# A change to a kernel

A Trainium2 kernel in raw Bass. Each change is traced through the code before it is run; then its result is given, and at the end why.

## The inputs

From the reference program:

~~~python
kernel_name = 'mk_gnn_preln_d4_gnn_r8_9f9e7b'
~~~

The reference program's inputs, by name, type and shape:

~~~text
x: float32 [512, 512]
src: int32 [16384]
dst: int32 [16384]
L0_gnn_Wq: float32 [512, 512]
L0_gnn_bq: float32 [512]
L0_gnn_Wk: float32 [512, 512]
L0_gnn_bk: float32 [512]
L0_gnn_Wv: float32 [512, 512]
L0_gnn_bv: float32 [512]
L0_gnn_Wo: float32 [512, 512]
L0_gnn_bo: float32 [512]
L0_gnn_W1: float32 [512, 1024]
L0_gnn_b1: float32 [1024]
L0_gnn_W2: float32 [1024, 512]
L0_gnn_b2: float32 [512]
L0_gnn_g1: float32 [512]
L0_gnn_be1: float32 [512]
L0_gnn_g2: float32 [512]
L0_gnn_be2: float32 [512]
L1_gnn_wc: float32 [512, 512]
L1_gnn_wn: float32 [512, 512]
L1_gnn_bias: float32 [512]
L2_gnn_gate_W: float32 [512, 4]
L2_gnn_gate_b: float32 [4]
L2_gnn_Wl: float32 [4, 2, 512, 512]
L2_gnn_bl: float32 [4, 2, 512]
L2_gnn_Wr: float32 [4, 2, 512, 512]
L3_gnn_W: float32 [512, 512]
L3_gnn_b: float32 [512]
~~~

## The kernel

This version passes the check below. Parts that the changes do not touch are left out, as marked.

~~~python
from contextlib import ExitStack
import numpy as np
import concourse.bass as bass
from concourse import mybir
from concourse.alu_op_type import AluOpType as ALU
ACT = mybir.ActivationFunctionType
F32 = mybir.dt.float32
F32R = mybir.dt.float32r
F16 = mybir.dt.float16
BF16 = mybir.dt.bfloat16
I32 = mybir.dt.int32
AX_X = mybir.AxisListType.X
P = 128
EPS = 1e-5
TOP_K = 2
def build(nc, d, out):
    N, D = d["x"].shape
    E = d["src"].shape[0]
    NT = N // P
    DT = D // P
    FT = 2 * D // P
    CH = E // P
    HEADS = 8
# ... lines 24 to 27 left out
    HN = N // 2
    STEPS = 2 * NT
    DIRECT = 2
    HALF = N // 2
    DIGIT = 3
    ONE = 127 - 9
# ... lines 34 to 38 left out
    FAR = 2.0 ** 100
# ... lines 40 to 48 left out
    MAT = NT * D * 4
# ... lines 50 to 54 left out
    x_sb = place("x_sb", [P, NT, D], F32, rX)
    h_sb = place("h_sb", [P, NT, D], F32, rH)
# ... lines 57 to 64 left out
    ct_hi = place("ct_hi", [P, NT, N], F32R, rCT)
# ... lines 66 to 71 left out
    half_sum = place("half_sum", [P, HEADS // 2, HN], F32, rQK + 3 * MAT)
# ... lines 73 to 90 left out
    no_edge = place("no_edge", [P, NT, N], BF16, rM)
# ... lines 92 to 98 left out
    edge_i = place("edge_i", [P, 2, CH], I32, rEP + MAT)
    edge_f = place("edge_f", [P, 2, CH], F32, rEP + MAT + 1024)
    part_no = place("part_no", [P, 2, CH], I32, rEP + MAT + 1024)
    inner = place("inner", [P, 2, CH], I32, rEP + MAT + 2048)
    edge_m = place("edge_m", [P, 2, CH], F32, rEP + MAT + 3072)
    edge_w = place("edge_w", [P, CH], F32, rEP + MAT + 4096)
    iota_n = place("iota_n", [P, N], F16, rEP + MAT + 4608)
    packed = place("packed", [P, HALF], I32, rEP + MAT + 5632)
    inner_dst = place("inner_dst", [P, CH], F16, rEP + MAT + 6656)
    checked = place("checked", [P, 2], F32, rEP + MAT + 7680)
    slow_flag = place("slow_flag", [P, 1], I32, rEP + MAT + 7712)
    distance = place("distance", [P, ACT_CHUNKS, P], F16, rEP + 2 * MAT)
    zeros = place("zeros", [P, N], F16, rEP)
    digits = place("digits", [P, NT, N], I32, rEP + 2 * MAT)
# ... lines 113 to 138 left out
    in_deg, inv_in, isd, deg_1 = (node_cols[:, i, :] for i in range(4))
# ... lines 140 to 152 left out
    ident = place("ident", [P, P], F32, region(P * 4))
    m_bf = place("m_bf", [P, HN], BF16, rBL)
    neg_ident = place("neg_ident", [P, P], BF16, rBL + HN * 2)
    s_bf = place("s_bf", [P, HEADS, HN], BF16, rM + NT * N * 2)
# ... lines 157 to 159 left out
    def matrix(a, rows=slice(0, D), cols=slice(0, D)):
        return a[rows, cols].rearrange("(t p) n -> p t n", p=P)
    w1, w2 = d["L0_gnn_W1"], d["L0_gnn_W2"]
    units = [matrix(w1, cols=slice(j * D, (j + 1) * D)) for j in range(2)]
    units += [matrix(w2, rows=slice(j * D, (j + 1) * D)) for j in range(2)]
# ... lines 165 to 176 left out
    LN0, LN1, LN2, LN3, LN4, LN5 = range(6)
    ln_order = [(LN0, t) for t in range(NT)] + [(LN1, t) for t in range(NT)]
    ln_order += [(LN2, 0)] + [x for t in range(1, NT) for x in ((LN2, t), (LN3, t - 1))] + [(LN3, NT - 1)]
    ln_order += [(k, t) for k in (LN4, LN5) for t in range(NT)]
    def ln_no(k, t):
        return ln_order.index((k, t)) + 1
    out_order = [(k, t) for k in (LN0, LN3, LN4, LN5) for t in range(NT)]
# ... lines 184 to 193 left out
    with ctx:
        ps = ctx.enter_context(nc.psum_tensor("ps", [P, 8, 512], F32))
        def sem(name):
            return ctx.enter_context(nc.semaphore(name))
        x_in = [sem(f"x_in{t}") for t in range(NT)]
        edges_in = sem("edges_in")
# ... lines 200 to 206 left out
        consts = sem("consts")
        neg_made = sem("neg_made")
        onehot = sem("onehot")
        onehot_act = sem("onehot_act")
# ... lines 211 to 213 left out
        ct_hi_made = sem("ct_hi_made")
        total_ask = sem("total_ask")
        total_done = sem("total_done")
        flag_made = sem("flag_made")
        all_onehot = sem("all_onehot")
        all_used = sem("all_used")
        all_copied = sem("all_copied")
# ... lines 221 to 226 stand in the diff
        ln_var = sem("ln_var")
        ln_rstd = sem("ln_rstd")
        ln_scale = sem("ln_scale")
# ... lines 230 to 238 left out
        zero_made = sem("zero_made")
# ... lines 240 to 242 left out
        exp_done, prob_done = sem("exp_done"), sem("prob_done")
# ... lines 244 to 300 left out
        def probabilities(engine, i, heads):
            e = e_bufs[i % E_BUFS][:, heads]
            return engine.tensor_tensor(e, e, rsum[:, i % 2:i % 2 + 1, :].to_broadcast(list(e.shape)), ALU.mult)
        @block.sync
        def _(sp):
            for t in range(NT):
                sp.dma_start(x_sb[:, t, :], d["x"][t * P:(t + 1) * P, :]).then_inc(x_in[t], 16)
# ... lines 308 to 338 left out
            for u, src in enumerate(units):
# ... lines 340 to 348 left out
            for t in range(NT):
                sp.wait_ge(x4_made, t + 1)
                sp.dma_start(out[t * P:(t + 1) * P, :], x_sb[:, t, :]).then_inc(stored, 16)
# ... lines 352 to 363 stand in the diff
            gp.wait_ge(consts, 4)
            def split_lo(u):
                gp.wait_ge(hi_made, u + 1)
                gp.wait_ge(*(w_spent[u - 2] if u >= 2 else (wo_done, NT)))
                s = u % 2
                gp.tensor_tensor(w_lo[s][:, 0:2], stage[s][:, 0:2], f32(w_hi[s][:, 0:2]), ALU.subtract)
                gp.tensor_tensor(w_lo[s][:, 2:4], stage[s][:, 2:4], f32(w_hi[s][:, 2:4]), ALU.subtract)\
                  .then_inc(lo_made, 1)
            def split_lo_tile(u, k):
                if k == 0:
                    gp.wait_ge(hi_made, u + 1)
                s = u % 2
                ins = gp.tensor_tensor(w_lo[s][:, k], stage[s][:, k], f32(w_hi[s][:, k]), ALU.subtract)
                if k == DT - 1:
                    ins.then_inc(lo_made, 1)
            def rstd_of(k):
                for t in range(NT):
                    power(ln_no(k, t))
            def power(n):
                gp.wait_ge(ln_var, n)
                gp.tensor_tensor(rstd[:, n - 1:n], vareps[:, n - 1:n], half_neg, ALU.pow).then_inc(ln_rstd, 1)
            def add_row(i, t, target, done):
                slot = rows_in[i][1]
                if t == 0:
# ... lines 388 to 397 stand in the diff
            split_lo_tile(W1A, DT - 1)
            for i in range(DIRECT, STEPS):
                e = e_bufs[i % E_BUFS]
                gp.wait_ge(exp_done, 2 * i + 1)
                gp.wait_ge(sums_made, i)
                gp.tensor_tensor(pool_sum[:], e[:, 0:2], e[:, 2:4], ALU.add).then_inc(pool_half, 1)
            gp.wait_ge(sums_made, STEPS)
            add_row(BO, 1, h_sb, bo_added)
            gp.wait_ge(prob_done, 2 * STEPS)
            add_row(BO, 2, h_sb, bo_added)
            add_row(BO, 3, h_sb, bo_added)
            rstd_of(LN1)
            gp.wait_ge(h_ready, NT)
            split_lo(W1B)
            gp.memset(ones[:], 1.0).then_inc(ones_made, 1)
            gp.wait_ge(pow_ask, 1)
            gp.tensor_tensor(isd[:], deg_1[:], half_neg.to_broadcast([P, NT]), ALU.pow).then_inc(pow_made, 1)
            gp.wait_ge(tr_done, tr_no(T1, NT - 1))
            add_row(B2, 0, h_sb, b2_added)
            split_lo(W2A)
            for t in range(1, NT):
                add_row(B2, t, h_sb, b2_added)
            split_lo(W2B)
            for t in range(NT):
                add_row(BETA2, t, x_sb, be2_added)
            split_lo(WN)
            for k, t in ln_order[2 * NT:4 * NT]:
                power(ln_no(k, t))
            split_lo(WC)
            for t in range(NT):
                gp.wait_ge(ln_out, ln_out_no(LN3, t))
                add_row(BIAS1, t, x_sb, bias1_added)
            split_lo(FIRST_EXPERT)
            rstd_of(LN4)
            gp.wait_ge(tr_lo, split_no(T4, NT - 1))
            for u in range(FIRST_EXPERT + 1, W_LAST + 1):
                split_lo(u)
            rstd_of(LN5)
        @block.scalar
        def _(act):
            def split_hi(u):
                act.wait_ge(stage_in[u % 2], 16 * (u // 2 + 1))
                act.wait_ge(*(w_spent[u - 2] if u >= 2 else ((q_done, DT), (k_done, DT))[u]))
                nc.scalar.activation(w_hi[u % 2][:], stage[u % 2][:], ACT.Copy).then_inc(hi_made, 1)
            def normalise(k, t, dst, src, func):
                n = ln_no(k, t)
                act.wait_ge(ln_scale, ln_out_no(k, t))
                nc.scalar.activation(dst[:, t, :], src[:, t, :], func, scale=rstd[:, n - 1:n],
                                     bias=shift[:, n - 1:n]).then_inc(ln_out, 1)
            def transposed_hi(k, bank, only=None):
                for t in range(NT) if only is None else [only]:
                    act.wait_ge(tr_done, tr_no(k, t))
                    place_of = wo_bank(t) if k == T1 else bank + t
                    nc.scalar.activation(T_hi[:, :, t * P:(t + 1) * P],
                                         ps[:, place_of, :].rearrange("p (k n) -> p k n", k=DT),
# ... lines 453 to 460 stand in the diff
                    if first >= RING:
                        act.wait_ge(onehot_used, g + (first - RING) // UN + 1)
                    act.wait_ge(onehot_act, turn + 1)
                    for s in range(ACT_CHUNKS):
                        c = g * UN + (first + UN - ACT_CHUNKS + s)
                        last = nc.scalar.activation(distance[:, s, :], iota_n[:, 0:P], ACT.Abs, scale=-1.0,
                                                    bias=edge_m[:, 1, bass.ds(c, 1)])
                    last.then_inc(distance_made, 1)
                    act.wait_ge(distance_made, turn + 1)
# ... lines 470 to 479 stand in the diff
            packed_one_hots(RING, RING)
            for j in range(PAIRS):
                act.wait_ge(q_done, j + 1)
# ... lines 483 to 486 left out
            for j in range(PAIRS):
                act.wait_ge(k_done, j + 1)
                nc.scalar.activation(k_sb[:, j, :], ps[:, k_bank(j), :], ACT.Identity, bias=bk[:, j:j + 1])\
# ... lines 490 to 496 stand in the diff
                        act.wait_ge(pv_done, 2 * (i - E_BUFS) + g + 1)
                    act.wait_ge(centred, 2 * i + g + 1)
                    heads = e_bufs[i % E_BUFS][:, g * HEADS // 2:(g + 1) * HEADS // 2]
                    nc.scalar.activation(heads.rearrange("p (w b) n -> p w b n", w=2), group_scores(i, g), ACT.Exp,
                                         scale=SCALE).then_inc(exp_done, 1)
            def attended_out(half):
                act.wait_ge(pv_done, 2 * NT * (half + 1))
                nc.scalar.activation(att_sb[:, :, half * HN:(half + 1) * HN], attended(), ACT.Copy)\
                  .then_inc(att_made, 1)
            def coarse_scores(i, g):
# ... lines 507 to 509 left out
                heads = s_bf[:, g * HEADS // 2:(g + 1) * HEADS // 2]
                nc.scalar.activation(heads.rearrange("p (w b) n -> p w b n", w=2), group_scores(i, g), ACT.Copy)\
                  .then_inc(coarse_made, 1)
            coarse_scores(0, 0)
            for i in range(STEPS):
# ... lines 515 to 517 left out
                if DIRECT <= i + 1 < STEPS:
# ... lines 519 to 521 left out
                if i + 2 < STEPS:
# ... lines 523 to 526 left out
            for n, s in enumerate(C_ROWS):
                act.wait_ge(c_tr, n + 1)
                nc.scalar.activation(c_hi[:, s, :], ps[:, s, :], ACT.Copy).then_inc(c_hi_made, 1)
# ... lines 530 to 532 left out
            for j in range(FT):
# ... lines 534 to 536 left out
                nc.scalar.activation(ff_hi[:, j, :], ps[:, j, :], ACT.Relu, bias=b1[:, j:j + 1])\
# ... lines 538 to 541 left out
            nc.scalar.activation(reach_2[:], ps[:, 7, 0:2 * NT].rearrange("p (t w) -> p t w", t=NT), ACT.Copy)\
              .then_inc(reach_out, 1)
            for t in range(NT):
                normalise(LN3, t, h_sb, x_sb, ACT.Relu)
# ... lines 546 to 548 left out
            for t in range(NT):
                act.wait_ge(beta_done, t + 1)
                nc.scalar.activation(R_hi[:, t, :], ps[:, t, :], ACT.Copy).then_inc(beta_hi_made, 1)
            split_hi(FIRST_EXPERT)
            split_hi(FIRST_EXPERT + 1)
            for t in range(NT):
                normalise(LN4, t, h_sb, x_sb, ACT.Relu)
                act.wait_ge(ln_out, ln_out_no(LN4, t))
                nc.scalar.activation(R4_hi[:, t, :], h_sb[:, t, :], ACT.Copy).then_inc(hr_hi_made, 1)
# ... lines 558 to 560 left out
            for j in range(DT):
                act.wait_ge(agg_sum, j + 1)
                nc.scalar.activation(agg_hi[:, j, :], tmp[:, j, :], ACT.Copy).then_inc(agg_hi_made, 1)
                if j == 0:
                    act.wait_ge(gate_rows_done, 1)
                    nc.scalar.activation(gate_rows[0:2 * EXPERTS, :], ps[0:2 * EXPERTS, 3, :], ACT.Copy)\
# ... lines 567 to 569 left out
            for e in range(EXPERTS):
                u = FIRST_EXPERT + 4 * e
                split_hi(u + 2)
                for j in range(DT):
                    act.wait_ge(hid_done, DT * e + j + 1)
                    nc.scalar.activation(hid_hi[:, j, :], ps[:, j, :], ACT.Relu, bias=bl0[:, e, j:j + 1])\
                      .then_inc(hid_hi_made, 1)
                split_hi(u + 3)
                for t in range(NT):
                    act.wait_ge(z_done, NT * e + t + 1)
                    nc.scalar.activation(z_hi[:, t, :], ps[:, 4 + t, :], ACT.Copy).then_inc(z_hi_made, 1)
                split_hi(u + 4)
                if e == 0:
                    nc.scalar.activation(loop_hi[:], f32(c_hi[:]), ACT.Copy).then_inc(loop_copied, 1)
                if e == EXPERTS - 1:
                    act.wait_ge(bl_in[e % 2], 16 * (e // 2 + 1))
                    for t in range(NT):
                        act.wait_ge(x3_made, NT * e)
                        nc.scalar.activation(part[:, t, :], row_bl[e % 2][:], ACT.Copy, scale=gate[:, t, e:e + 1])                          .then_inc(bl_gated, 1)
                    break
                for t in range(NT):
                    act.wait_ge(own_made, NT * e + t + 1)
                    nc.scalar.activation(part[:, t, :], part[:, t, :], ACT.Copy, scale=gate[:, t, e:e + 1])\
# ... lines 593 to 596 left out
            act.wait_ge(row_in[b3_slot], 16 * (1 + sum(s == b3_slot for _, s in rows_in[:B3])))
            for t in range(NT):
                nc.scalar.activation(tmp[:, t, :], row[b3_slot][:], ACT.Copy, scale=reach[:, t:t + 1])                  .then_inc(bias_row_made, 1)
            for t in range(NT):
                normalise(LN5, t, h_sb, x_sb, ACT.Relu)
                if t >= WHOLE:
                    act.wait_ge(ln_out, ln_out_no(LN5, t))
                    nc.scalar.activation(R_hi[:, t, :], h_sb[:, t, :], ACT.Copy).then_inc(last_hi_made, 1)
            for j in range(DT):
                act.wait_ge(mix_done, j + 1)
                nc.scalar.activation(agg_hi[:, j, :], ps[:, j, :], ACT.Copy).then_inc(mix_hi_made, 1)
        @block.vector
        def _(v):
            order = [0]
            def link(ins):
                order[0] += 1
                ins.then_inc(dve, 1)
                v.wait_ge(dve, order[0])
            def norm_stats(k, t, src):
                n = ln_no(k, t)
                link(nc.vector.bn_stats(stats[:], src[:, t, :]))
                link(nc.vector.bn_aggr(moments[:, n - 1, :], stats[:]))
                nc.vector.tensor_scalar(vareps[:, n - 1:n], moments[:, n - 1, 1:2], EPS,
                                        deg_1[:, t:t + 1] if k == LN5 else None, ALU.add,
                                        ALU.mult if k == LN5 else ALU.bypass).then_inc(ln_var, 1)
            def norm_shift(k, t):
                n = ln_no(k, t)
                v.wait_ge(ln_rstd, n)
                nc.vector.scalar_tensor_tensor(shift[:, n - 1:n], moments[:, n - 1, 0:1], -1.0, rstd[:, n - 1:n],
                                               ALU.mult, ALU.mult).then_inc(ln_scale, 1)
            def norm_scaled(k, t, gain, goal, base):
                n = ln_no(k, t)
                link(nc.vector.scalar_tensor_tensor(h_sb[:, t, :], h_sb[:, t, :], moments[:, n - 1, 0:1], gain[:],
                                                    ALU.subtract, ALU.mult))
                v.wait_ge(ln_rstd, n)
                return nc.vector.scalar_tensor_tensor(goal, h_sb[:, t, :], rstd[:, n - 1:n], base, ALU.mult, ALU.add)
            def wait_row(i):
                slot = rows_in[i][1]
                v.wait_ge(row_in[slot], 16 * (1 + sum(s == slot for _, s in rows_in[:i])))
                return row[slot]
            def transposed_lo(k, bank, t):
                v.wait_ge(tr_hi, split_no(k, t))
                cols = slice(t * P, (t + 1) * P)
# ... lines 640 to 663 stand in the diff
                with v.Fori(0, count // UN) as g:
                    if first >= RING:
                        v.wait_ge(onehot_used, g + (first - RING) // UN + 1)
                    own = UN - ACT_CHUNKS
                    chunks, slots = bass.ds(g * UN + first, own), bass.ds(g * UN + first % RING, own)
# ... lines 669 to 674 stand in the diff
                        last = nc.vector.tensor_scalar(one_src[:, bass.ds(slot, 1), :].squeeze(1), iota_n[:, 0:HALF],
                                                       edge_m[:, 0, bass.ds(c, 1)], edge_w[:, bass.ds(c, 1)],
                                                       ALU.is_equal, ALU.mult)
                    last.then_inc(onehot, 1)
# ... lines 679 to 683 left out
            counted = ps[:, 7, 0:HALF]
            link(nc.vector.tensor_scalar(packed[:], counted, W_SCALE, 2.0 ** 24, ALU.mult, ALU.min))
            for digit in range(2 * NT):
                half, quarter = digit // NT, digit % NT
                last = nc.vector.tensor_scalar(digits[:, quarter, half * HALF:(half + 1) * HALF], packed[:],
                                               DIGIT * digit, 2 ** DIGIT - 1 if digit < 2 * NT - 1 else 2 ** 24 - 1,
# ... lines 690 to 709 stand in the diff
                                            ALU.is_equal)
                    nc.vector.tensor_scalar(all_src[:, s, :], iota_n[:], edge_f[:, 0, bass.ds(c, 1)], None,
                                            ALU.is_equal).then_inc(all_onehot, 1)
                nc.vector.tensor_copy(edge_f[:], edge_i[:]).then_inc(edges_whole, 1)
# ... lines 714 to 717 left out
                    for s in range(UW):
                        v.wait_ge(all_used, g * UW + (s + 1 - UW))
                        whole_one_hots(s, g * UW + s)
                v.wait_ge(all_used, CH)
# ... lines 722 to 731 stand in the diff
            bv_row = wait_row(BV)
# ... lines 733 to 740 stand in the diff
                if i < DIRECT:
                    v.wait_ge(coarse_made, i + 1)
                    v.wait_ge(score_done, 2 * (i + 1))
                    nc.vector.tensor_tensor(s_max[:].rearrange("p (w b) n -> p w b n", w=2),
                                            s_bf[:, 0:4].rearrange("p (w b) n -> p w b n", w=2), group_scores(i, 1),
                                            ALU.max).then_inc(max_read, 1)
                else:
                    v.wait_ge(coarse_made, 2 * i)
                    nc.vector.tensor_tensor(s_max[:], s_bf[:, 0:4], s_bf[:, 4:8], ALU.max).then_inc(max_read, 1)
                v.wait_ge(max_read, i + 1)
                link(nc.vector.tensor_tensor(s_max[:, 0:2], s_max[:, 0:2], s_max[:, 2:4], ALU.max))
                if i >= 1:
# ... lines 753 to 770 stand in the diff
                nc.vector.tensor_tensor(r, half_sum[:, 0], half_sum[:, 1], ALU.add).then_inc(sums_made, 1)
# ... lines 772 to 782 stand in the diff
                v.wait_ge(bo_added, t + 1)
                link(nc.vector.tensor_tensor(h_sb[:, t, :], ps[:, wo_bank(t), :], h_sb[:, t, :], ALU.add))
                norm_stats(LN1, t, h_sb)
            def h1_finish(t):
                norm_scaled(LN1, t, g1_row, h_sb[:, t, :], be1_row[:]).then_inc(h_ready, 1)
# ... lines 788 to 800 left out
            link(nc.vector.tensor_reduce(out_deg[:], f32(c_hi[:]), AX_X, ALU.add))
# ... lines 802 to 812 left out
            with v.If(slow > 0):
# ... lines 814 to 816 left out
                nc.vector.tensor_reduce(inv_out[:], f32(c_lo[:]), AX_X, ALU.add).then_inc(c_lo_made, 1)
# ... lines 818 to 821 left out
            link(nc.vector.tensor_scalar(no_edge_nan[:], no_edge_nan[:], 0.0, None, ALU.mult))
# ... lines 823 to 828 left out
            for t in range(NT):
                nc.vector.tensor_scalar(tmp[:, t, 0:P], ident[:], inv_in[:, t:t + 1], None, ALU.mult)\
# ... lines 831 to 834 left out
            def x1_finish(t):
                v.wait_ge(be2_added, t + 1)
                link(norm_scaled(LN2, t, g2_row, x_sb[:, t, :], x_sb[:, t, :]))
                norm_stats(LN3, t, x_sb)
            for t in range(NT):
                v.wait_ge(w2_done, t + 1)
                v.wait_ge(b2_added, t + 1)
                ins = nc.vector.tensor_tensor(h_sb[:, t, :], ps[:, t, :], h_sb[:, t, :], ALU.add)
                ins.then_inc(y2_read, 1)
                if t >= 2:
                    norm_shift(LN3, t - 2)
                v.wait_ge(y2_read, t + 1)
                norm_stats(LN2, t, h_sb)
# ... lines 848 to 852 left out
            norm_shift(LN3, NT - 2)
            x1_finish(NT - 1)
            transposed_lo(T3, 4, 2)
            norm_shift(LN3, NT - 1)
# ... lines 857 to 864 left out
            nc.vector.tensor_tensor(fold[:], ident[:, 0:EXPERTS], ident[:, EXPERTS:2 * EXPERTS], ALU.add)              .then_inc(gate_split, 1)
# ... lines 866 to 868 left out
            nc.vector.tensor_tensor(reach[:], reach[:], isd[:], ALU.mult).then_inc(reach_made, 1)
            for t in range(NT):
                v.wait_ge(alpha_done, t + 1)
                v.wait_ge(bias1_added, t + 1)
                nc.vector.tensor_tensor(x_sb[:, t, :], ps[:, 4 + t, :], x_sb[:, t, :], ALU.add)\
# ... lines 874 to 893 left out
            for j in range(DT):
                v.wait_ge(agg_done, j + 1)
                nc.vector.tensor_tensor(tmp[:, j, :], ps[:, 4 + j, :], inv_in_row[:], ALU.mult).then_inc(agg_sum, 1)
# ... lines 897 to 921 left out
            def near_part(e, t):
                v.wait_ge(bl_gated, t + 1)
                v.wait_ge(near_done, NT * e + t + 1)
                nc.vector.scalar_tensor_tensor(part[:, t, :], ps[:, t, :], inv_gate[:, t:t + 1], part[:, t, :],
                                               ALU.mult, ALU.add).then_inc(near_added, 1)
            def last_own(e, t):
                v.wait_ge(own_done, NT * e + t + 1)
                v.wait_ge(near_added, t + 1)
                nc.vector.scalar_tensor_tensor(part[:, t, :], ps[:, 4 + t, :], gate[:, t, e:e + 1], part[:, t, :],
                                               ALU.mult, ALU.add).then_inc(expert_sum, 1)
            for e in range(EXPERTS):
# ... lines 933 to 955 left out
                if e == 0:
                    v.wait_ge(loop_copied, 1)
                    for t in range(NT):
                        diagonal = loop_hi[:, t, t * P:(t + 1) * P]
                        nc.vector.tensor_tensor(diagonal, f32(diagonal), ident[:], ALU.add).then_inc(loop_made, 1)
# ... lines 961 to 979 left out
                for t in range(NT):
                    if e == EXPERTS - 1:
                        last_own(e, t)
                    else:
                        v.wait_ge(near_done, NT * e + t + 1)
                        v.wait_ge(own_gated, NT * e + t + 1)
                        nc.vector.scalar_tensor_tensor(part[:, t, :], ps[:, 4 + t, :], inv_gate[:, t:t + 1],
                                                       part[:, t, :], ALU.mult, ALU.add).then_inc(expert_sum, 1)
                    if e == EXPERTS - 1 and t >= 1:
                        norm_shift(LN5, t - 1)
                    v.wait_ge(expert_sum, NT * e + t + 1)
                    nc.vector.scalar_tensor_tensor(x_sb[:, t, :], part[:, t, :], 0.0, x_sb[:, t, :], ALU.max,
                                                   ALU.add).then_inc(x3_made, 1)
                    if e == EXPERTS - 1:
                        v.wait_ge(x3_made, NT * e + t + 1)
                        norm_stats(LN5, t, x_sb)
            norm_shift(LN5, NT - 1)
            for t in range(WHOLE, NT):
                v.wait_ge(last_hi_made, t - WHOLE + 1)
                nc.vector.tensor_tensor(R_lo[:, t, :], h_sb[:, t, :], f32(R_hi[:, t, :]), ALU.subtract)\
# ... lines 1000 to 1004 left out
            for t in range(NT):
                v.wait_ge(ln_out, ln_out_no(LN5, t))
                nc.vector.tensor_scalar(x_sb[:, t, :], x_sb[:, t, :], no_edge_nan[:, t:t + 1], None, ALU.add)                  .then_inc(nan_added, 1)
            def finish(t):
                v.wait_ge(last_sum, t + 1)
                v.wait_ge(nan_added, t + 1)
                nc.vector.scalar_tensor_tensor(x_sb[:, t, :], tmp[:, t, :], 0.0, x_sb[:, t, :], ALU.max, ALU.add)                  .then_inc(x4_made, 1)
            for t in range(NT):
                v.wait_ge(last_done, t + 1)
                v.wait_ge(bias_row_made, t + 1)
                nc.vector.scalar_tensor_tensor(tmp[:, t, :], ps[:, 4 + t, :], isd[:, t:t + 1], tmp[:, t, :],
                                               ALU.mult, ALU.add).then_inc(last_sum, 1)
                finish(t)
        @block.tensor
        def _(pe):
# ... lines 1020 to 1026 left out
            def col(t):
                return slice(t * P, (t + 1) * P)
            def transposes(bank, t):
                for j in range(DT):
                    last = nc.tensor.transpose(ps[:, bank, col(j)], h_sb[:, t, col(j)], ident[:])
# ... lines 1032 to 1037 left out
            def sums_over_edges(bank, counts_hi, counts_lo, r_hi, r_lo, ready, value, together, done):
# ... lines 1039 to 1043 left out
                for k in range(together):
# ... lines 1045 to 1047 left out
                    if k == 0:
                        with pe.If(slow > 0):
                            pe.wait_ge(ready, value + NT)
                            for t in range(NT):
                                for kk in range(NT):
                                    nc.tensor.matmul(ps[:, bank + t, :], counts_lo[:, kk, col(t)], r_hi[:, kk, :],
                                                     start=False, stop=False, skip_group_check=True)
# ... lines 1055 to 1059 left out
            def count_groups(first, count):
                for g in range(first, first + count):
                    pe.wait_ge(onehot, g + 1)
                    pe.wait_ge(onehot_act, g + 2)
                    for s in range(g * UN % RING, g * UN % RING + UN):
                        last = nc.tensor.matmul(ps[:, 7, 0:HALF], one_dst[:, s, :], one_src[:, s, :],
                                                start=False, stop=False, skip_group_check=True)
# ... lines 1067 to 1073 left out
            def values_part(t, *steps):
                plain_rows_tile(v_bank(t), t, T_sb, w_v, v_done, steps)
            def plain_columns_tile(bank, j, w, done):
                for k in range(DT):
# ... lines 1078 to 1089 stand in the diff
            for j, ready in enumerate((1, 1, 2, 2)):
                plain_columns_tile(j, j, w_q, q_done)
                count_groups(groups, ready)
                groups += ready
            pe.wait_ge(raw_in["k"], 16)
            for j, ready in enumerate((2, 2, 3, 3)):
                if k_bank(j) == 0:
                    pe.wait_ge(q_made, 1)
                plain_columns_tile(k_bank(j), j, w_k, k_done)
                count_groups(groups, ready)
                groups += ready
# ... lines 1101 to 1111 stand in the diff
            with pe.If(slow > 0):
                def count(slot, value, start):
                    pe.wait_ge(all_onehot, value)
                    for t in range(NT):
                        last = nc.tensor.matmul(ps[:, 4 + t, :], all_dst[:, slot, col(t)], all_src[:, slot, :],
                                                start=start, stop=False, skip_group_check=True)
                    last.then_inc(all_used, 1)
                for s in range(UW):
                    count(s, s + 1, s == 0)
                with pe.Fori(1, CH // UW) as g:
                    for s in range(UW):
                        count(s, g * UW + (s + 1), False)
                pe.wait_ge(all_copied, 2)
            def twice(a):
                return a.unsqueeze(1).to_broadcast([P, 2, HN])
# ... lines 1127 to 1133 stand in the diff
                    pe.wait_ge(exp_done, n - 2)
                q = slice(half * HN, (half + 1) * HN)
                for b in range(2):
                    nc.tensor.matmul(ps[:, slot_bank(i, g) + b, :], neg_ident[:], twice(no_edge[:, mt, q]),
                                     start=True, stop=False, skip_group_check=True)
                for h in range(4 * g, 4 * g + 4):
                    rows, j = slice(HD * (h % 2), HD * (h % 2 + 1)), h // 2
                    last = nc.tensor.matmul(score_of(i, h), k_sb[rows, j, col(mt)], q_sb[rows, j, q], start=False,
                                            stop=False, skip_group_check=True)
                last.then_inc(score_done, 1)
            def centre(i, g):
                pe.wait_ge(max_done, i + 1)
                for b in range(2):
                    last = nc.tensor.matmul(ps[:, slot_bank(i, g) + b, :], neg_ident[:], twice(m_bf[:]), start=False,
                                            stop=True, skip_group_check=True)
                last.then_inc(centred, 1)
            def values(i, part_no):
# ... lines 1151 to 1155 left out
                pe.wait_ge(prob_done, 2 * i + part_no + 1)
                for h in range(4 * part_no, 4 * part_no + 4):
                    rows = slice(HD * (h % 2), HD * (h % 2 + 1))
                    goal = ps[rows, h // 4, (h // 2 % 2) * HN:(h // 2 % 2 + 1) * HN]
                    last = nc.tensor.matmul(goal, v_sb[:, mt, h * HD:(h + 1) * HD], e_bufs[i % E_BUFS][:, h, :],
                                            start=mt == 0 and h % 4 < 2, stop=mt == NT - 1 and h % 4 >= 2,
                                            skip_group_check=True)
# ... lines 1163 to 1169 stand in the diff
                    pe.wait_ge(exp_done, 2 * STEPS - 2)
                    plain_rows_tile(wo_bank(0), 0, att_sb, w_o, wo_done)
                centre(i, 0)
                centre(i, 1)
# ... lines 1174 to 1192 stand in the diff
            def count_transposes(src, bank, s, done):
                for t in range(NT):
                    last = nc.tensor.transpose(ps[:, bank, col(t)], f32(src[:, t, col(s)]), ident[:])
                last.then_inc(done, 1)
            pe.wait_ge(exp_done, 2 * STEPS)
            for s in C_ROWS[:2]:
                count_transposes(ct_hi, s, s, c_tr)
            values(STEPS - 1, 0)
            values(STEPS - 1, 1)
# ... lines 1202 to 1206 left out
            for s in C_ROWS[2:]:
                count_transposes(ct_hi, s, s, c_tr)
# ... lines 1209 to 1211 left out
            for half in range(2):
                pe.wait_ge(tr_lo, split_no(T1, 2 * half + 1))
                n = slice(half * HN, (half + 1) * HN)
                for j in range(DT):
# ... lines 1216 to 1218 left out
                    for k in range(DT):
                        last = mm3(ps[:, j, n], hi[:, k, col(j)], lo[:, k, col(j)], T_hi[:, k, n], T_lo[:, k, n],
                                   half == 0 and k == 0, k == DT - 1, skip_group_check=True)
# ... lines 1222 to 1252 left out
            for t in range(NT):
                for k in range(NT - (t == NT - 1)):
                    reached(t, c_hi, k, start=t == 0 and k == 0, stop=False, skip_group_check=True)
            with pe.If(slow > 0):
                for t in range(NT):
                    for k in range(NT):
                        reached(t, c_lo, k, start=False, stop=False, skip_group_check=True)
            reached(NT - 1, c_hi, NT - 1, start=False, stop=True, skip_group_check=True).then_inc(reach_done, 1)
# ... lines 1261 to 1278 left out
            for t in range(NT):
                for k in range(NT):
                    if k == NT - 1:
                        with pe.If(slow > 0):
                            for kk in range(NT):
                                nc.tensor.matmul(ps[:, t, :], ct_lo[:, kk, col(t)], R_hi[:, kk, :], start=False,
                                                 stop=False, skip_group_check=True)
# ... lines 1286 to 1312 left out
            for k in range(DT):
                nc.tensor.matmul(ps[0:2 * EXPERTS, 3, :], gw[:, k, :], T_hi[:, k, :], start=k == 0, stop=False,
                                 skip_group_check=True)
# ... lines 1316 to 1419 left out
~~~

## The check

Each version is built for the chip and then run in the instruction-level simulator with its race detector on. The run must end, and the outputs must be finite and agree with the reference within bounds. A version can fail by a data race, a semaphore race, a deadlock, NaN or inf, wrong values, a read of memory that it has not written, or a refusal by the build. The simulator fills memory that was never written with NaN and refuses most reads of bytes that still belong to an earlier tile. The race detector takes semaphore waits and drains, with what follows from them, as order. Queue order serves between TensorE's matmuls and transposes, except in the row-tile case below; on another engine it does not order a compute instruction's write after an earlier compute instruction's read, whatever the distance. It also counts as data races, when nothing orders them, two engines on one PSUM bank and 32-partition quadrant, reads included; two matmuls from different row tiles of one tiling mode into one bank and quadrant; and two Pool instructions in which different Q7 cores both read or both write the same 16 partitions, the cores being counted from each operand's start partition. A wait on an engine's compute instruction covers its earlier compute instructions. Most reads of SBUF or PSUM bytes last written under another tensor's name are refused, padding included.

## Change 1, to the kernel above

~~~diff
--- before.py
+++ after.py
@@ -221,6 +221,9 @@
         ct_ready = sem("ct_ready")
         T_made = sem("T_made")
         edges_whole = sem("edges_whole")
+        inner_made, part_made, edge_cast, weight_made = (sem("inner_made"), sem("part_made"), sem("edge_cast"),
+                                                         sem("weight_made"))
+        first_half = sem("first_half")
         sums_made, rinv_made, pool_half = sem("sums_made"), sem("rinv_made"), sem("pool_half")
         dve = sem("dve")
         pool = sem("pool")
@@ -352,12 +355,12 @@
             sp.wait_ge(stored, 16 * NT)
         @block.gpsimd
         def _(gp):
+            gp.memset(zeros[:], 0.0).then_inc(zero_made, 1)
             gp.iota(iota_n[:], pattern=[[1, N]], base=0, channel_multiplier=0,
                     allow_small_or_imprecise_dtypes=True).then_inc(consts, 1)
             gp.memset(ident[:], 0.0).then_inc(pool, 1)
             gp.memset(half_neg, -0.5).then_inc(consts, 1)
             gp.memset(one_col, 1.0).then_inc(consts, 1)
-            gp.memset(zeros[:], 0.0).then_inc(zero_made, 1)
             gp.wait_ge(pool, 1)
             gp.affine_select(out=ident[:], in_=ident[:], compare_op=ALU.not_equal, fill=1.0, base=0,
                              pattern=[[-1, P]], channel_multiplier=1).then_inc(consts, 1)
@@ -388,10 +391,20 @@
                     gp.wait_ge(row_in[slot], 16 * (1 + sum(s == slot for _, s in rows_in[:i])))
                 ins = gp.tensor_tensor(target[:, t, :], target[:, t, :], row[slot][:], ALU.add)
                 ins.then_inc(done, 1)
-            rstd_of(LN0)
+            for t in range(NT - 1):
+                power(ln_no(LN0, t))
+            gp.wait_ge(inner_made, 2)
+            gp.tensor_copy(inner_dst[:], inner[:, 1, :]).then_inc(edge_cast, 1)
+            gp.tensor_copy(edge_m[:], inner[:]).then_inc(onehot_act, 1)
+            power(ln_no(LN0, NT - 1))
+            gp.wait_ge(part_made, 2)
+            gp.tensor_tensor(part_no[:, 1, :], part_no[:, 0, :], part_no[:, 1, :], ALU.add).then_inc(part_made, 1)
+            gp.wait_ge(part_made, 3)
+            gp.tensor_scalar(edge_w[:].bitcast(I32), part_no[:, 1, :], DIGIT * 2.0 ** 23, ONE * 2.0 ** 23, ALU.mult,
+                             ALU.add).then_inc(weight_made, 1)
             gp.wait_ge(digits_made, 1)
             add_row(BO, 0, h_sb, bo_added)
-            gp.wait_ge(ct_ready, 1)
+            gp.wait_ge(total_ask, 1)
             for k in range(DT - 1):
                 split_lo_tile(W1A, k)
             gp.wait_ge(sums_made, 1)
@@ -453,8 +466,6 @@
                                          ACT.Copy).then_inc(tr_hi, 1)
             act.dma_start(edge_i[:, 0, :], d["src"].rearrange("(p c) -> p c", p=P)).then_inc(edges_in, 16)
             act.dma_start(edge_i[:, 1, :], d["dst"].rearrange("(p c) -> p c", p=P)).then_inc(edges_in, 16)
-            for t in range(NT):
-                normalise(LN0, t, h_sb, x_sb, ACT.Relu)
             def packed_one_hots(first, count):
                 with act.Fori(0, count // UN) as g:
                     turn = g + first // UN
@@ -470,10 +481,17 @@
                     slot = g * UN + (first % RING + UN - ACT_CHUNKS)
                     nc.scalar.activation(one_dst[:, bass.ds(slot, ACT_CHUNKS), :], distance[:], ACT.Relu, scale=-1.0,
                                          bias=one_col).then_inc(onehot_act, 1)
-            for t in range(NT):
+            def whole_T(t):
                 act.wait_ge(tr_done, tr_no(T0, t))
                 nc.scalar.activation(T_sb[:, :, t * P:(t + 1) * P], ps[:, t, :].rearrange("p (k n) -> p k n", k=DT),
                                      ACT.Copy).then_inc(T_made, 1)
+            for t in range(NT - 1):
+                normalise(LN0, t, h_sb, x_sb, ACT.Relu)
+            whole_T(0)
+            whole_T(1)
+            normalise(LN0, NT - 1, h_sb, x_sb, ACT.Relu)
+            whole_T(2)
+            whole_T(3)
             act.wait_ge(consts, 4)
             packed_one_hots(0, RING)
             act.wait_ge(cols_in, 16 * (5 + EXPERTS))
@@ -490,7 +508,7 @@
                   .then_inc(k_made, 1)
             split_hi(W1A)
             act.wait_ge(digits_made, 1)
-            nc.scalar.activation(ct_hi[:], digits[:], ACT.Copy).then_inc(ct_hi_made, 1)
+            nc.scalar.activation(ct_hi[:], digits[:], ACT.Copy, accum_out=checked[:, 0:1]).then_inc(ct_hi_made, 1)
             def exponentials(i):
                 for g in range(2):
                     if i >= E_BUFS:
@@ -640,24 +658,27 @@
                 place_of = wo_bank(t) if k == T1 else bank + t
                 nc.vector.tensor_tensor(T_lo[:, :, cols], ps[:, place_of, :].rearrange("p (k n) -> p k n", k=DT),
                                         f32(T_hi[:, :, cols]), ALU.subtract).then_inc(tr_lo, 1)
-            for t in range(NT):
+            for t in range(NT - 1):
                 v.wait_ge(x_in[t], 16)
                 norm_stats(LN0, t, x_sb)
                 if t >= 1:
                     norm_shift(LN0, t - 1)
+            v.wait_ge(edges_in, 32)
+            nc.vector.tensor_scalar(inner[:, 0, :], edge_i[:, 0, :], HALF - 1, None, ALU.bitwise_and)\
+              .then_inc(inner_made, 1)
+            nc.vector.tensor_scalar(inner[:, 1, :], edge_i[:, 1, :], P - 1, None, ALU.bitwise_and)\
+              .then_inc(inner_made, 1)
+            norm_shift(LN0, NT - 2)
+            v.wait_ge(x_in[NT - 1], 16)
+            norm_stats(LN0, NT - 1, x_sb)
+            nc.vector.tensor_scalar(part_no[:, 0, :], edge_i[:, 0, :], 8, None, ALU.logical_shift_right)\
+              .then_inc(part_made, 1)
+            nc.vector.tensor_scalar(part_no[:, 1, :], edge_i[:, 1, :], 7, None, ALU.logical_shift_right)\
+              .then_inc(part_made, 1)
             norm_shift(LN0, NT - 1)
-            v.wait_ge(edges_in, 32)
-            link(nc.vector.tensor_scalar(inner[:, 0, :], edge_i[:, 0, :], HALF - 1, None, ALU.bitwise_and))
-            link(nc.vector.tensor_scalar(inner[:, 1, :], edge_i[:, 1, :], P - 1, None, ALU.bitwise_and))
-            nc.vector.tensor_copy(edge_m[:], inner[:]).then_inc(onehot_act, 1)
-            link(nc.vector.tensor_copy(inner_dst[:], inner[:, 1, :]))
-            link(nc.vector.tensor_scalar(part_no[:, 0, :], edge_i[:, 0, :], 8, None, ALU.logical_shift_right))
-            link(nc.vector.tensor_scalar(part_no[:, 1, :], edge_i[:, 1, :], 7, None, ALU.logical_shift_right))
-            link(nc.vector.tensor_scalar(part_no[:, 1, :], part_no[:, 1, :], DIGIT, ONE, ALU.mult, ALU.add))
-            edge_bits = edge_w[:].bitcast(I32)
-            link(nc.vector.scalar_tensor_tensor(edge_bits, part_no[:, 0, :], NT * DIGIT, part_no[:, 1, :],
-                                                ALU.mult, ALU.add))
-            link(nc.vector.tensor_scalar(edge_bits, edge_bits, 23, None, ALU.logical_shift_left))
+            v.wait_ge(consts, 4)
+            nc.vector.tensor_scalar(neg_ident[:], ident[:], -1.0, None, ALU.mult).then_inc(neg_made, 1)
+            v.wait_ge(edge_cast, 1)
             v.wait_ge(onehot_act, 1)
             v.wait_ge(consts, 4)
             def packed_one_hots(first, count):
@@ -669,6 +690,8 @@
                     nc.vector.tensor_tensor(one_dst[:, slots, :],
                                             iota_n[:, 0:P].unsqueeze(1).to_broadcast([P, own, P]),
                                             inner_dst[:, chunks].unsqueeze(2).to_broadcast([P, own, P]), ALU.is_equal)
+                    if first == 0:
+                        v.wait_ge(weight_made, 1)
                     for s in range(UN):
                         c = g * UN + (first + s)
                         slot = g * UN + (first % RING + s)
@@ -690,20 +713,17 @@
                                                ALU.logical_shift_right, ALU.bitwise_and)
             last.then_inc(digits_made, 1)
             v.wait_ge(digits_made, 1)
-            link(nc.vector.tensor_reduce(in_deg[:], digits[:], AX_X, ALU.add))
-            link(nc.vector.tensor_reduce(checked[:, 0:1], in_deg[:], AX_X, ALU.add))
+            nc.vector.tensor_scalar(no_edge[:], digits[:], 0.0, FAR, ALU.is_equal, ALU.mult).then_inc(neg_made, 1)
             link(nc.vector.tensor_reduce(checked[:, 1:2], counted, AX_X, ALU.max))
             link(nc.vector.tensor_scalar(checked[:, 1:2], checked[:, 1:2], 2.0 ** 24 / W_SCALE, -(2.0 ** 24), ALU.is_ge,
                                          ALU.mult))
+            v.wait_ge(ct_hi_made, 1)
             nc.vector.tensor_tensor(checked[:, 0:1], checked[:, 0:1], checked[:, 1:2], ALU.add).then_inc(total_ask, 1)
-            nc.vector.tensor_scalar(no_edge[:], digits[:], 0.0, FAR, ALU.is_equal, ALU.mult)
-            nc.vector.tensor_scalar(neg_ident[:], ident[:], -1.0, None, ALU.mult).then_inc(neg_made, 1)
             v.wait_ge(total_done, 1)
             nc.vector.tensor_scalar(slow_flag[0:1, :], ps[0:1, 7, 0:1], float(E), None, ALU.not_equal)\
               .then_inc(flag_made, 1)
             v.wait_ge(flag_made, 1)
             slow = v.value_load(slow_flag[0:1, 0:1], min_val=0, max_val=1)
-            v.wait_ge(ct_hi_made, 1)
             with v.If(slow > 0):
                 def whole_one_hots(s, c):
                     nc.vector.tensor_scalar(all_dst[:, s, :], iota_n[:], edge_f[:, 1, bass.ds(c, 1)], None,
@@ -722,10 +742,11 @@
                 nc.vector.tensor_copy(ct_hi[:], ps[:, 4:8, :]).then_inc(all_copied, 1)
                 v.wait_ge(all_copied, 1)
                 nc.vector.tensor_tensor(ct_lo[:], ps[:, 4:8, :], f32(ct_hi[:]), ALU.subtract)
-                nc.vector.tensor_reduce(in_deg[:], ps[:, 4:8, :], AX_X, ALU.add)
+                nc.vector.tensor_copy(digits[:], ps[:, 4:8, :])
                 nc.vector.tensor_scalar(no_edge[:], ps[:, 4:8, :], 0.0, FAR, ALU.is_equal, ALU.mult)\
                   .then_inc(all_copied, 1)
                 v.wait_ge(all_copied, 2)
+            link(nc.vector.tensor_reduce(in_deg[:], digits[:], AX_X, ALU.add))
             link(nc.vector.tensor_scalar(inv_in[:], in_deg[:], 1.0, None, ALU.max))
             nc.vector.reciprocal(inv_in[:], inv_in[:]).then_inc(ct_ready, 1)
             nc.vector.tensor_scalar(deg_1[:], in_deg[:], 1.0, None, ALU.add).then_inc(pow_ask, 1)
@@ -733,8 +754,7 @@
             def values_in(t):
                 v.wait_ge(v_done, t + 1)
                 nc.vector.tensor_tensor(v_sb[:, t, :], ps[:, v_bank(t), :], bv_row[:], ALU.add).then_inc(v_made, 1)
-            for t in range(2):
-                values_in(t)
+            values_in(0)
             def maxima(i):
                 if i >= 1:
                     v.wait_ge(max_done, i)
@@ -753,18 +773,25 @@
                     v.wait_ge(centred, 2 * i)
                 nc.vector.tensor_tensor(m_bf[:], s_max[:, 0], s_max[:, 1], ALU.max).then_inc(max_done, 1)
             maxima(0)
+            values_in(1)
             for i in range(STEPS):
                 e = e_bufs[i % E_BUFS]
-                if 1 <= i < STEPS - 1:
+                if i == 1 or DIRECT < i < STEPS - 1:
                     maxima(i + 1)
-                if i == 1:
-                    values_in(3)
-                v.wait_ge(exp_done, 2 * (i + 1))
                 r = rsum[:, i % 2, :]
-                if i < DIRECT:
+                if i == 0:
+                    v.wait_ge(exp_done, 1)
+                    nc.vector.tensor_tensor(half_sum[:, 0:2], e[:, 0:2], e[:, 2:4], ALU.add).then_inc(first_half, 1)
+                    v.wait_ge(exp_done, 2)
+                    link(nc.vector.tensor_tensor(half_sum[:, 2:4], e[:, 4:6], e[:, 6:8], ALU.add))
+                    v.wait_ge(first_half, 1)
+                    link(nc.vector.tensor_tensor(half_sum[:, 0:2], half_sum[:, 0:2], half_sum[:, 2:4], ALU.add))
+                elif i < DIRECT:
+                    v.wait_ge(exp_done, 2 * (i + 1))
                     link(nc.vector.tensor_tensor(half_sum[:], e[:, 0:4], e[:, 4:8], ALU.add))
                     link(nc.vector.tensor_tensor(half_sum[:, 0:2], half_sum[:, 0:2], half_sum[:, 2:4], ALU.add))
                 else:
+                    v.wait_ge(exp_done, 2 * (i + 1))
                     link(nc.vector.tensor_tensor(half_sum[:, 0:2], e[:, 4:6], e[:, 6:8], ALU.add))
                     v.wait_ge(pool_half, i - DIRECT + 1)
                     link(nc.vector.tensor_tensor(half_sum[:, 0:2], half_sum[:, 0:2], pool_sum[:], ALU.add))
@@ -772,11 +799,18 @@
                 if i == 0:
                     maxima(1)
                     values_in(2)
+                if i == 1:
+                    values_in(3)
                 v.wait_ge(sums_made, i + 1)
                 nc.vector.reciprocal(r, r).then_inc(rinv_made, 1)
+                if i == 1:
+                    maxima(DIRECT + 1)
                 v.wait_ge(rinv_made, i + 1)
-                probabilities(nc.vector, i, slice(0, HEADS // 2)).then_inc(prob_done, 1)
-                probabilities(nc.vector, i, slice(HEADS // 2, HEADS)).then_inc(prob_done, 1)
+                if i < STEPS - 2:
+                    probabilities(nc.vector, i, slice(0, HEADS)).then_inc(prob_done, 2)
+                else:
+                    probabilities(nc.vector, i, slice(0, HEADS // 2)).then_inc(prob_done, 1)
+                    probabilities(nc.vector, i, slice(HEADS // 2, HEADS)).then_inc(prob_done, 1)
             g1_row, be1_row = wait_row(GAMMA1), wait_row(BETA1)
             def h1_start(t):
                 v.wait_ge(wo_done, t + 1)
@@ -1078,12 +1112,17 @@
                     last = nc.tensor.matmul(ps[:, bank, :], w[:, k, col(j)], T_sb[:, k, :], start=k == 0,
                                             stop=k == DT - 1)
                 last.then_inc(done, 1)
-            for t in range(NT):
+            def blank(count):
+                for _ in range(count):
+                    nc.tensor.matmul(ps[:, 7, :], zeros[:, 0:P], zeros[:], start=True, stop=False,
+                                     skip_group_check=True)
+            pe.wait_ge(zero_made, 1)
+            blank(14)
+            for t, fill in enumerate((0, 2, 4, 2)):
                 pe.wait_ge(ln_out, ln_out_no(LN0, t))
                 pe.wait_ge(consts, 4)
                 transposes(t, t)
-            pe.wait_ge(zero_made, 1)
-            nc.tensor.matmul(ps[:, 7, :], zeros[:, 0:P], zeros[:], start=True, stop=False, skip_group_check=True)
+                blank(fill)
             pe.wait_ge(T_made, NT)
             pe.wait_ge(raw_in["q"], 16)
             groups = 0
@@ -1101,11 +1140,10 @@
             pe.wait_ge(q_made, PAIRS)
             pe.wait_ge(raw_in["v"], 16)
             values_part(0, 0, 1, 2, 3)
-            values_part(1, 0, 1)
+            values_part(1, 0)
             pe.wait_ge(total_ask, 1)
             nc.tensor.matmul(ps[0:1, 7, 0:1], checked[:, 0:1], one_col, start=True, stop=True).then_inc(total_done, 1)
-            values_part(1, 2, 3)
-            values_part(2, 0)
+            values_part(1, 1, 2)
             pe.wait_ge(flag_made, 1)
             slow = pe.value_load(slow_flag[0:1, 0:1], min_val=0, max_val=1)
             pe.wait_ge(k_made, PAIRS)
@@ -1127,7 +1165,7 @@
             def scores(i, g):
                 mt, half, n = i % NT, i // NT, 2 * i + g
                 if n == 0:
-                    pe.wait_ge(neg_made, 1)
+                    pe.wait_ge(neg_made, 2)
                 elif n == 2:
                     pe.wait_ge(v_made, 2)
                 elif n > 2:
@@ -1163,7 +1201,8 @@
                 last.then_inc(pv_done, 1)
             scores(0, 0)
             scores(0, 1)
-            values_part(2, 1, 2)
+            values_part(1, 3)
+            values_part(2, 0, 1)
             for i in range(STEPS):
                 if i == STEPS - 1:
                     pe.wait_ge(raw_in["o"], 16)
@@ -1174,19 +1213,22 @@
                 if i == 0:
                     scores(1, 0)
                 if i == 1:
-                    values_part(3, 0)
+                    values_part(3, 1)
+                if i == 2:
+                    scores(i + 1, 1)
                 if i >= 2:
                     values(i - 2, 0)
-                if i + 1 < STEPS:
+                if i + 1 < STEPS and i != 2:
                     scores(i + 1, 1)
                 if i >= 2:
                     values(i - 2, 1)
                 if i + 2 < STEPS:
                     scores(i + 2, 0)
                 if i == 0:
-                    values_part(2, 3)
+                    values_part(2, 2, 3)
+                    values_part(3, 0)
                 if i == 1:
-                    values_part(3, 1, 2, 3)
+                    values_part(3, 2, 3)
             values(STEPS - 2, 0)
             values(STEPS - 2, 1)
             plain_rows_tile(wo_bank(1), 1, att_sb, w_o, wo_done)
~~~

### Trace

1. Hunks in order.
 - New semaphores `inner_made`, `part_made`, `edge_cast`, `weight_made`, `first_half`.
 - Pool memsets `zeros` first.
 - Pool takes over `inner_dst`, `edge_m` and the making of `edge_w`; its `ct_ready` wait becomes `total_ask`.
 - ACT interleaves LN0 with `whole_T`; the `ct_hi` copy gains `accum_out=checked[:, 0:1]`.
 - DVE computes `inner` and `part_no` around LN0 tile 3 and makes `neg_ident` early.
 - `weight_made` is waited on in the one-hot loop.
 - `in_deg` is reduced after the slow block; `no_edge` moves earlier.
 - `values_in`, `maxima`, the i = 0 sums and the probabilities are reordered or merged.
 - PE gains blanks into bank 7, `values_part` is split differently, `neg_made` is awaited at 2, and `scores(3, 1)` moves ahead of `values(0, 0)`.

2. LN0 order. DVE runs tiles 0 to 2, waits `edges_in` 32, makes `inner`, then `norm_shift(LN0, 2)` waits `ln_rstd` 3. Pool has done powers 1 to 3, waits `inner_made` 2, copies, then power 4 waits `ln_var` 4. DVE gives that in `norm_stats(LN0, NT - 1, x_sb)` before waiting for `ln_rstd` 4. ACT normalises 0 to 2, takes T 0 and 1, normalises 3, takes T 2 and 3; PE transposes t after `ln_out` t+1. There is no cycle.

3. Are the new Pool operands ordered? `part_no` is written by two DVE shifts, each incrementing `part_made`. Pool waits 2, adds in place, increments to 3, waits 3, then writes `edge_w`. The third increment can only follow the wait for 2, so neither wait has two possible sources. Pool's own wait for 3 covers the in-place result. All operands start at partition 0 in SBUF, which Pool may access. `edge_w` is read only after `v.wait_ge(weight_made, 1)`, and `inner_dst` and `edge_m` only after `edge_cast` and `onehot_act`.

4. Is the new arithmetic the old arithmetic? From the input list E is 16384, so CH is 128; MAT is 8192 and N is 512, so NT is 4. The old code built an exponent in three lines: `part_no[:, 1, :], DIGIT, ONE`, then `part_no[:, 0, :], NT * DIGIT`, then a shift by 23. The exponent is 118 + 3·(dst>>7) + 12·(src>>8).
 The new code has `part_no[:, 0, :], edge_i[:, 0, :], 8, None, ALU.logical_shift_right`, a plain shift giving 0 or 1. It then adds `part_no[:, 0, :], part_no[:, 1, :]`, and finally `DIGIT * 2.0 ** 23, ONE * 2.0 ** 23`. The exponent is 118 + 3·(dst>>7) + 3·(src>>8).
 Is the factor NT supplied elsewhere? The printed writers of `part_no` are these three instructions, and none multiplies by 4.

5. Run numbers. src = 300, dst = 5: old exponent 118 + 12 = 130, digit 4. New exponent is 121, digit 1. src = 10, dst = 130 also has digit 1. src = 300, dst = 400: old digit 7, new digit 4. The unpacking still uses `half, quarter = digit // NT, digit % NT`, so digit 1 is half 0, quarter 1. The edge 300→5 is therefore counted as source 300 & 255 = 44, destination 128 + 5 = 133. Digits 5, 6 and 7 receive no edge. Edges with src below 256 land correctly; those with src at 256 or above all land in the wrong place.
 The fp32 arithmetic is otherwise exact: multiples of 2^23 with small factors, below 2^31.

6. Could the slow path repair this? It starts where the digit total differs from `float(E)`. Every edge still adds one to some digit. With edges spread over the 512×512 pairs, the mean per cell is 1/16, doubled at most by merging, so a 3-bit digit of 7 is not exceeded in practice. The total stays 16384 and `slow` is 0. The input's edge distribution is not shown, so this assumes no heavy repetition. The wrong `digits` go to `ct_hi`, `no_edge`, `in_deg` and every aggregation.

7. Could it become NaN instead? Lines around `no_edge_nan` are left out; it is multiplied by 0.0, so an infinity there would become NaN, perhaps for a node without edges. Sources at 256 and above keep only their edges with dst in quarter 3, about 8 each for a uniform graph. An empty one among 256 has a chance near one in twelve. In the softmax itself the masked cells hold the same large offset for all heads and the maximum is subtracted, so it stays finite.

8. The total: `accum_out` sums the fp32 copies of `digits`, which the Trainium skill describes as the ScalarE accumulator output along the free dimension. DVE waits `ct_hi_made` 1 before adding `checked[:, 1:2]`, itself linked. `total_ask` still follows. Ordered.

9. `neg_made`: `neg_ident` makes 1 and `no_edge` makes 2, both on DVE; PE's wait for 2 needs both. `in_deg` reads `digits` before `maxima(0)`, hence before any exponential can write the E buffers. Whether `w_lo` shares bytes with `digits` is in left-out lines.

10. Blanks. `blank(14)` waits `zero_made`; all blanks are in bank 7 with zeros and `start=True`, ahead of `count_groups` on the TensorE queue. The last blank leaves bank 7 at zero with its bits set, so the counts accumulate properly.

11. Attention, first trips. i = 0: `first_half` is awaited before the third add; heads 0–3 and 4–7 are all summed. `values_in(1)` needs `v_done` 2, from `values_part(1, 3)` after the first scores; `scores(1, 0)` needs `v_made` 2, which follows. i = 1: `maxima(3)` needs `coarse_made` 6, hence `scores(3, 1)`, which needs `exp_done` 5. With three or more E buffers, exponential 2 needs no `pv_done`, and moving `scores(3, 1)` first is harmless; with two buffers it would block. E_BUFS is not shown. Middle trip i = 3: `maxima(4)` waits `centred` 8. Last: i = 6 gives `maxima(7)`. Each maximum is taken once.

12. Merged probabilities add 2 to `prob_done`, matching waits of 2i + 1 and 2i + 2; steps 6 and 7 stay split. The Trainium skill speaks of compute increments by 1, without saying that a larger one is refused.

13. Weighing. The missing factor NT in the edge exponent is certain on every schedule and moves about half the edges to other cells, while the total check still holds. The other doubts (two E buffers, hidden aliases, an empty source) are only possible. The forecast is finite, wrong outputs.

Verdict before the run: it gives wrong values (chance of passing: 3 in 100).

### Result

The version produced NaN or inf.

~~~text
NonfiniteError: node_cols_134 has 4 nonfinite elements, 0.78125%
~~~

## Trying a fix

Steps 4 and 5 found the missing factor NT. Step 7 likely gives the message: 4 of the 128·4 = 512 elements of `node_cols_134` are 0.78125%, likely four nodes left without edges by the misfiled sources, marked through `no_edge_nan`. That line's surroundings are left out.

~~~diff
--- before.py
+++ after.py
@@ -672,5 +672,5 @@
             v.wait_ge(x_in[NT - 1], 16)
             norm_stats(LN0, NT - 1, x_sb)
-            nc.vector.tensor_scalar(part_no[:, 0, :], edge_i[:, 0, :], 8, None, ALU.logical_shift_right)\
+            nc.vector.tensor_scalar(part_no[:, 0, :], edge_i[:, 0, :], 6, NT, ALU.logical_shift_right, ALU.bitwise_and)\
               .then_inc(part_made, 1)
             nc.vector.tensor_scalar(part_no[:, 1, :], edge_i[:, 1, :], 7, None, ALU.logical_shift_right)\
~~~

For src below 512, `src >> 6` lies in 0 to 7, and masking with NT = 4 leaves 4·(src>>8). Pool's sum then gives digits 0 to 7 and exponents 118 to 139, as before the change. The pair of bit operations is already used for `digits`. No instruction, wait or byte is added. The remaining risk is a fault hidden by the early stop, such as `w_lo` sharing bytes with `digits` or a narrow E ring. Chance of passing: 88 in 100.

The patched version passed the check.

The run confirms that restoring the factor of NT in `part_no[:, 0, :]` cures the fault; the patched version was not run on a chip. No wait is added and no part of the change is given up. The run does not show that the four elements were nodes without edges or that `no_edge_nan` marked them, which was a guess at left-out lines.

## Why change 1 failed

Packing and unpacking must agree; the rule is the code's own arithmetic. `half, quarter = digit // NT, digit % NT` makes one source half worth NT digits, and `part_no[:, 0, :], NT * DIGIT` kept to that before the change. `edge_i[:, 0, :], 6, NT` with `ALU.bitwise_and` restores 4·(src>>8), for 12·(src>>8) + 3·(dst>>7). A chip would compute the same wrong counts.

The trace in hindsight. Steps 4 and 5 found the fault correctly. The wrong turn is step 7, which puts an empty source at "near one in twelve", and step 13, which ranks it as only possible. That figure rests on step 7's "about 8 each for a uniform graph". The input list fixes E at 16384 and so CH at 128, but the edge distribution is not shown. A graph that leaves such a source about 4 edges would give 256·e^-4, about 4.7 empty sources, close to the four reported.

The printed `no_edge_nan[:], no_edge_nan[:], 0.0, None, ALU.mult`, later added to `x_sb`, is a form that turns an infinity into NaN and carries it to the output. Step 7 saw this and still let the finite outcome lead. Step 6's conclusion that the total check cannot see moved edges holds. The doubts about E_BUFS and about left-out aliases also apply to the patched version, which met no such fault.

To carry over. When a packing formula is split over engines, recompute the packed index for each field against the unpacking. If counts move, ask which rows become empty and whether a printed step turns an empty row into NaN, without assuming a uniform graph where the edge distribution is not shown.
